# A change to a kernel

A Trainium2 kernel in raw Bass. Each change is traced through the code before it is run; then its result is given, and at the end why.

## The inputs

The reference program's inputs, by name, type and shape:

~~~text
x: float32 [32, 128, 32, 32]
L0_conv_gamma: float32 [128]
L0_conv_beta: float32 [128]
L0_conv_w_in: float32 [256, 128]
L0_conv_b_in: float32 [256]
L0_conv_w_ih: float32 [512, 256]
L0_conv_b_ih: float32 [512]
L0_conv_w_hh: float32 [512, 512]
L0_conv_b_hh: float32 [512]
L0_conv_w_out: float32 [128, 512]
L0_conv_b_out: float32 [128]
L0_ffn_router_w: float32 [128, 8]
L0_ffn_router_b: float32 [8]
L0_ffn_expert_w: float32 [8, 128, 128]
L0_ffn_expert_b: float32 [8, 128]
L1_conv_kernel: float32 [128, 9, 1, 128]
L1_conv_bias: float32 [128]
L1_ffn_W: float32 [128, 128]
L1_ffn_V: float32 [128, 128]
L1_ffn_gamma: float32 [128]
L1_ffn_beta: float32 [128]
~~~

## The kernel

This version passes the check below. Parts that the changes do not touch are left out, as marked.

~~~python
import concourse.bass as bass
from concourse import mybir
from contextlib import ExitStack
F32 = mybir.dt.float32
BF16 = mybir.dt.bfloat16
U32 = mybir.dt.uint32
ALU = mybir.AluOpType
ACT = mybir.ActivationFunctionType
B, C, HH, WW = 32, 128, 32, 32
L = HH * WW
STEPS = 4
TOK = STEPS * B
# ... lines 13 to 15 left out
RIN, RH = 256, 512
KI, KH = RIN // 128, RH // 128
NE = 8
TAPS, PAD = 9, 4
EPS_C, EPS_T, EPS_BN = 1e-6, 1e-5, 1e-5
# ... lines 21 to 33 left out
def metaformer(nc, x, w_inT, b_in, w_ihT, b_ih, w_hhT, b_hh, w_outT, b_out, gamma0, beta0,
# ... lines 35 to 37 left out
    with ctx:
        def sb(name, shape, dt=F32):
            return ctx.enter_context(nc.sbuf_tensor(name, shape, dt))
        def sem(name):
            return ctx.enter_context(nc.semaphore(name))
        X = sb("X", [128, B, L])
        XR = sb("XR", [128, 2, L])
        LROW = sb("LROW", [128, 2, WW, B])
        CI = sb("CI", [128, 2, B, WW])
# ... lines 47 to 51 left out
        WOUT = sb("WOUT", [128, KH, C])
        EW = sb("EW", [128, NE * C])
# ... lines 54 to 58 left out
        VT = sb("VT", [128, C])
        EB = sb("EB", [NE, C])
        RB = sb("RB", [128, NE])
        BIN = sb("BIN", [128, KI])
        ZB = sb("ZB", [128, KI])
# ... lines 64 to 77 stand in the diff
        R0 = sb("R0", [128, 1])
        R4 = sb("R4", [128, 1])
        SC0, SH0, SC1, SH1, TMP0, TMP1 = (sb(n, [128, 1]) for n in ("SC0", "SH0", "SC1", "SH1", "TMP0", "TMP1"))
        XIN = sb("XIN", [128, 2, TOK])
        TH = sb("TH", [128, KI, TOK])
        INP = sb("INP", [128, 2, KI, TOK])
        HTOK = sb("HTOK", [128, 128])
# ... lines 85 to 90 stand in the diff
        LC = sb("LC", [128, TOK])
        CC = sb("CC", [128, IMGS, WW + 2 * PAD])
        GP = sb("GP", [128, 128])
        GR = sb("GR", [128, NE])
# ... lines 95 to 102 left out
        ST1, ST2, ST3 = (sb(n, [128, 6]) for n in ("ST1", "ST2", "ST3"))
        MV1, MV2, MV3 = (sb(n, [128, 2]) for n in ("MV1", "MV2", "MV3"))
        V1, V2, V3, V0, V4 = (sb(n, [128, 1]) for n in ("V1", "V2", "V3", "V0", "V4"))
        R1, R2, R3 = (sb(n, [128, 1]) for n in ("R1", "R2", "R3"))
        bank = [ctx.enter_context(nc.psum_tensor(f"bank{i}", [128, 512], F32)) for i in range(8)]
        bPRE = bank[0:2]
        EPS_BANKS = [bank[2], bank[3]]
        bZ, bC, bT, bM = bank[4], bank[5], bank[6], bank[7]
        WXSF = WXS[:, :, :].rearrange("p t s -> p (t s)")
        BR = WXSF[0:1, 0:2 * RH].rearrange("p (a n) -> p a n", a=2)
        BHI = WXSF[0:1, 1024:1280].bitcast(BF16)
        BMID = WXSF[0:1, 1280:1536].bitcast(BF16)
# ... lines 115 to 135 stand in the diff
         r2_ready, xlt_ready, t23_ps, xl_sb, cc_ready, conv_ps, y_ready, t3c_ready, t4_ps, mv3_ready, r3_ready,
         l_tok, t5_ps, lc_sb, wx_ps, wxs, lrow, spilled, xr_ld) = (sem(n) for n in (
             "xin_ready", "z_ps", "th_ready", "inp_ready", "pre_ready", "tanh_done", "ht_ps", "h_sb", "o_ps", "tc_ready", "t1_ps",
             "rt_ps", "moe_ps", "mv1_ready", "r1_ready", "mx_ready", "e_ready", "g_ready", "gt_ps", "gt_sb",
             "acc_ps", "acc_sb", "comb_done", "mv2_ready", "r2_ready", "xlt_ready", "t23_ps", "xl_sb", "cc_ready",
             "conv_ps", "y_ready", "t3c_ready", "t4_ps", "mv3_ready", "r3_ready", "l_tok", "t5_ps", "lc_sb",
             "wx_ps", "wxs", "lrow", "spilled", "xr_ld"))
# ... lines 143 to 152 stand in the diff
                   (G0[:, :], gamma0), (B0[:, :], beta0), (G1[:, :], gamma1), (B1[:, :], beta1),
                   (BR[:, 0, :], b_ih), (BR[:, 1, :], b_hh), (RB[:, :], router_b.partition_broadcast(128))]
        W_LD = 16 * len(weights)
        sp_waits, pool_waits, dve_waits = sem("sp_waits"), sem("pool_waits"), sem("dve_waits")
        def wait_first(eng, s, value, count):
            eng.wait_ge(s, value)
            eng.sem_inc(count, 1)
        block = ctx.enter_context(nc.Block())
        def run(body):
            def over(eng):
                for p0, n in SEGS:
# ... lines 164 to 168 left out
                    else:
                        with eng.Fori(p0, p0 + n) as p:
                            pair(p, 2 * p0)
# ... lines 172 to 181 stand in the diff
                wait_first(sp, xr_ld, 16 * r, sp_waits)
                sp.dma_start(xr_row(r), x_row(r)).then_inc(xr_ld, 16)
            def xr_row(r):
                return XR[:, bass.ds(r & 1, 1), :].rearrange("p a (b w) -> p (a b) w", b=B)
            def x_row(r):
                return x[:, :, bass.ds(some_row(r) * WW, WW)].rearrange("b c w -> c b w")
            def spill(r):
                wait_first(sp, lrow, PER_ROW * (r + 1), sp_waits)
# ... lines 190 to 196 stand in the diff
                xr_load(r)
            with sp.Fori(0, HH - 4) as r:
                spill(r)
                wait_first(sp, tc_ready, PER_ROW * (r + 3), sp_waits)
                xr_load(r + 4)
            for r in range(HH - 4, HH):
                spill(r)
                if r == HH - 4:
                    wait_first(sp, tc_ready, GROUPS, sp_waits)
            wait_first(sp, spilled, 16 * (HH + 2), sp_waits)
            def lr_load(r):
                wait_first(sp, lr_ld, 16 * r, sp_waits)
                sp.dma_start(XR[:, bass.ds(r & 1, 1), :].rearrange("p a n -> p (a n)"),
                             lt_rows[bass.ds(some_row(r), 1), :, :].rearrange("r c n -> (r c) n")).then_inc(lr_ld, 16)
            lr_load(0)
            lr_load(1)
            def four_rows(q, loads):
                for u in range(loads):
                    wait_first(sp, wx2_ps, 16 * q + 4 * u + 4, sp_waits)
                    lr_load(q * 4 + u + 2)
                wait_first(sp, added, 8 * q + 8, sp_waits)
                sp.dma_start(out[:, :, bass.ds((q & 7) * 4 * WW, 4 * WW)].rearrange("b c l -> c b l"),
                             X[:, :, bass.ds((q & 7) * 4 * WW, 4 * WW)]).then_inc(stored, 16)
# ... lines 220 to 222 left out
            wait_first(sp, stored, 16 * (HH // 4), sp_waits)
        @block.gpsimd
        def _(pool):
            own = [0]
            def link(ins):
# ... lines 228 to 250 stand in the diff
            nc.gpsimd.memset(V2[:, :], 0.0).then_inc(spilled, 16)
            pool.wait_ge(mv0_ready, 1)
            rstd(R0, V0, MV0, EPS_BN, r0_ready)
# ... lines 254 to 257 left out
            pool.wait_ge(norm_done, 64)
            gather(0, 0)
            pool.wait_ge(ys_zero, 1)
            def slot(i, s, on, nxt):
                q, l, n, o = i - LAG["conv"], i - LAG["ln"], i - LAG["put"], i - LAG["moe"]
                if "conv" in on:
# ... lines 264 to 268 left out
                    pool.wait_ge(y_ready, q)
                    b0 = (q & (PER_ROW - 1)) * IMGS
                    row = (q >> 3) & (HH - 1)
                    nc.gpsimd.tensor_tensor(
                        CC[:, :, PAD:PAD + WW],
                        CI[:, :, :, :].rearrange("p a b w -> p (a b) w")[:, bass.ds((row & 1) * B + b0, IMGS), :],
                        Y[:, bass.ds(b0, IMGS), :], ALU.add).then_inc(cc_ready, 1)
# ... lines 276 to 296 stand in the diff
                    b0 = (q & (PER_ROW - 1)) * IMGS
                    row = (q >> 3) & (HH - 1)
                    here = X[:, bass.ds(b0, IMGS), bass.ds(row * WW, WW)]
                    t3 = T3C[:, :].rearrange("p (b w) -> p b w", b=IMGS)
                    nc.gpsimd.tensor_tensor(t3, here, Y[:, bass.ds(b0, IMGS), :], ALU.add).then_inc(t3c_ready, 1)
                    wait_first(pool, t3c_ready, q + 1, pool_waits)
                    nc.gpsimd.tensor_copy(here, t3).then_inc(x3_ready, 1)
                if "ln" in on:
                    pool.wait_ge(lc_sb, l + 1)
                    row = (l >> 3) & (HH - 1)
                    wait_first(pool, spilled, 16 * row + 16, pool_waits)
                    nc.gpsimd.tensor_copy(
                        LROW[:, :, :, :].rearrange("p a w b -> p (a w) b")[
                            :, bass.ds((row & 1) * WW, WW), bass.ds((l & (PER_ROW - 1)) * IMGS, IMGS)],
# ... lines 311 to 347 stand in the diff
                    if "rnn" in on:
                        act.wait_ge(pre_ready, STEPS * g + t + 1)
                        nc.scalar.activation(HTOK[:, :], bPRE[t % 2][:, 0:128], ACT.Tanh).then_inc(tanh_done, 1)
# ... lines 351 to 354 left out
                if "put" in on:
                    act.wait_ge(acc_ps, n + 1)
                    act.wait_ge(t23_ps, n)
                    nc.scalar.copy(ACC[:, :], bT[:, 0:C]).then_inc(acc_sb, 1)
                if "z" in on:
                    act.wait_ge(z_ps, i + 1)
                    act.wait_ge(inp_ready, i)
                    for k in range(KI):
                        last = nc.scalar.activation(TH[:, k, :], bZ[:, k * TOK:(k + 1) * TOK], ACT.Tanh,
                                                    bias=ZB[:, k:k + 1])
# ... lines 365 to 367 left out
                if "conv" in on:
                    act.wait_ge(conv_ps, q + 1)
                    nc.scalar.activation(Y[:, bass.ds((q & (PER_ROW - 1)) * IMGS, IMGS), :],
                                         bC[:, 0:TOK].rearrange("p (b w) -> p b w", b=IMGS), ACT.Relu,
                                         bias=CB[:, 0:1]).then_inc(y_ready, 1)
                if "moe" in on:
                    act.wait_ge(mx_ready, o + 1)
                    nc.scalar.activation(EX[:, :], MX[:, 0:1], ACT.Exp, scale=-1.0, bias=MX[:, 1:2]).then_inc(e_ready, 1)
                step(3)
                if "put" in on:
# ... lines 378 to 380 left out
                    nc.scalar.copy(
# ... lines 382 to 384 left out
                        bC[:, TOK:2 * TOK].rearrange("p (s b) -> p s b", s=STEPS)).then_inc(xl_sb, 1)
                if "moe" in on:
                    act.wait_ge(gt_ps, o + 1)
                    nc.scalar.copy(GT[:, :], bM[0:NE, 256:256 + TOK]).then_inc(gt_sb, 1)
                if "ln" in on:
                    act.wait_ge(t5_ps, l + 1)
# ... lines 391 to 408 stand in the diff
        @block.vector
        def _(dve):
            own = [0]
            def link(ins):
                own[0] += 1
                ins.then_inc(dve_own, 1)
                dve.wait_ge(dve_own, own[0])
            dve.wait_ge(w_ld, W_LD)
            link(nc.vector.tensor_tensor(BR[:, 0, :], BR[:, 0, :], BR[:, 1, :], ALU.add))
            link(nc.vector.tensor_copy(BHI[:, :], BR[:, 0, :]))
            link(nc.vector.tensor_tensor(BR[:, 1, :], BR[:, 0, :], BHI[:, :], ALU.subtract))
# ... lines 420 to 425 stand in the diff
            nc.vector.tensor_copy(EW[:, 512:1024], bank[1][:, :]).then_inc(ewc_sb, 1)
            dve.wait_ge(ewc_ps, 3)
# ... lines 428 to 446 stand in the diff
            link(nc.vector.tensor_tensor(SC0[:, :], G0[:, :], R0[:, :], ALU.mult))
            nc.vector.tensor_scalar(WINS[:, :], WIN[:, :], SC0[:, 0:1], None, ALU.mult)
            link(nc.vector.tensor_tensor(TMP0[:, :], MV0[:, 0:1], SC0[:, :], ALU.mult))
# ... lines 450 to 456 stand in the diff
                    dve.wait_ge(o_ps, o + 1)
                    dve.wait_ge(xr_ld, 16 * ((o >> 3) + 1))
                    dve.wait_ge(moe_ps, o)
                    src = XR[:, :, :].rearrange("p a (b w) -> p (a b) w", b=B)[
                        :, bass.ds(((o >> 3) & 1) * B, B), bass.ds((o & (PER_ROW - 1)) * STEPS, STEPS)]
                    nc.vector.scalar_tensor_tensor(
                        TC[:, :].rearrange("p (s b) -> p s b", s=STEPS), bM[:, 0:TOK].rearrange("p (s b) -> p s b", s=STEPS),
                        BOUT[:, 0:1], src.rearrange("p b s -> p s b"), ALU.add, ALU.add).then_inc(tc_ready, 1)
                if "z" in on:
                    dve.wait_ge(th_ready, i + 1)
                    for k in range(KI):
                        last = nc.vector.scalar_tensor_tensor(
# ... lines 469 to 506 stand in the diff
                                                   ALU.mult, ALU.add).then_inc(lg, 1)
                    wait_first(dve, lg, o + 1, dve_waits)
                    nc.vector.max(MX[:, :], LG[:, :]).then_inc(mx_ready, 1)
                    wait_first(dve, mx_ready, o + 1, dve_waits)
                    nc.vector.max_index(IX[:, :], MX[:, :], LG[:, :]).then_inc(gate, 1)
                    dve.wait_ge(gate, 5 * o + 1)
                    dve.wait_ge(e_ready, o + 1)
                    nc.vector.tensor_copy(IXF[:, :], IX[:, :])
                    nc.vector.tensor_scalar(DN[:, :], EX[:, :], 1.0, None, ALU.add).then_inc(gate, 1)
                    dve.wait_ge(gate, 5 * o + 2)
                    nc.vector.reciprocal(G_1[:, :], DN[:, :]).then_inc(gate, 1)
                    dve.wait_ge(gate, 5 * o + 3)
                    nc.vector.tensor_tensor(G_2[:, :], EX[:, :], G_1[:, :], ALU.mult)
                    nc.vector.tensor_scalar(GA[:, :], IOTA[:, :], IXF[:, 0:1], G_1[:, 0:1], ALU.is_equal, ALU.mult
                                            ).then_inc(gate, 1)
# ... lines 522 to 527 left out
                    nc.vector.tensor_scalar(GR[:, :], GP[:, 0:NE], R1[:, 0:1], None, ALU.mult).then_inc(gr_ready, 1)
                    dve.wait_ge(gr_ready, o + 1)
                if "wx" in on:
                    dve.wait_ge(wx_ps, w + 1)
                    nc.vector.bn_stats(WXS[:, bass.ds(w & (GROUPS - 1), 1), :].rearrange("p t s -> p (t s)"), bZ[:, 256:256 + TOK]
                                       ).then_inc(wxs, 1)
            run(slot)(dve)
            dve.wait_ge(wxs, GROUPS)
            nc.vector.bn_aggr(MV4[:, :], WXS[:, :, :].rearrange("p t s -> p (t s)")).then_inc(mv4_ready, 1)
            dve.wait_ge(r4_ready, 1)
            link(nc.vector.tensor_tensor(SC1[:, :], G1[:, :], R4[:, :], ALU.mult))
            nc.vector.tensor_scalar(FWS[:, :], FW[:, :], SC1[:, 0:1], None, ALU.mult).then_inc(fws_ready, 1)
            link(nc.vector.tensor_tensor(TMP1[:, :], MV4[:, 0:1], SC1[:, :], ALU.mult))
            link(nc.vector.tensor_tensor(SH1[:, :], B1[:, :], TMP1[:, :], ALU.subtract))
            dve.wait_ge(fwst_ps, 1)
# ... lines 543 to 608 stand in the diff
                            for j in range(KH):
                                last = mm(bPRE[t % 2][B * j:B * j + B, 0:128], H[:, ph, k, pt, :],
                                          WHH[:, k, j * 128:(j + 1) * 128], start=False, stop=(k == KH - 1),
                                          skip_group_check=True)
                        last.then_inc(pre_ready, 1)
                    if t < STEPS - 1 and "rnn" in on:
                        inputs(t + 1, 1 - s)
                    if t == STEPS - 1 and "z" in on:
                        pe.wait_ge(inp_ready, i + 1)
                        inputs(0, s)
                    if "rnn" in on:
                        pe.wait_ge(tanh_done, STEPS * g + t + 1)
                        nc.tensor.transpose(bPRE[t % 2][:, 128:256], HTOK[:, :], IDN[:, :]).then_inc(ht_ps, 1)
                step(0)
                if "put" in on:
                    pe.wait_ge(gt_sb, n + 1)
                    mm(bT[:, 0:C], GT[:, :], EB[:, :], start=False, stop=True, skip_group_check=True).then_inc(acc_ps, 1)
                if "moe" in on:
                    pe.wait_ge(h_sb, STEPS * (o + 1))
                    for k in range(KH):
                        last = mm(bM[:, 0:TOK], WOUT[:, k, :], H[:, s, k, :, :].rearrange("p s b -> p (s b)"),
                                  start=(k == 0), stop=(k == KH - 1))
                    last.then_inc(o_ps, 1)
# ... lines 632 to 638 stand in the diff
                    last.then_inc(z_ps, 1)
                step(1)
                if "ln" in on:
# ... lines 642 to 644 left out
                    nc.tensor.transpose(bT[:, 256:256 + C], T3C[:, :], IDN[:, :]).then_inc(t4_ps, 1)
                if "conv" in on:
                    pe.wait_ge(cc_ready, q + 1)
                    if "put" in on:
# ... lines 649 to 654 stand in the diff
                                  CC[:, :, k:k + WW], start=(k == 0), stop=(k == TAPS - 1))
                    return last
# ... lines 657 to 661 left out
                if "moe" in on:
                    pe.wait_ge(tc_ready, o + 1)
                    if "ln" in on:
                        pe.wait_ge(l_tok, l + 1)
                    nc.tensor.transpose(bT[:, 0:C], TC[:, :], IDN[:, :]).then_inc(t1_ps, 1)
                    mm(bM[:, 128:128 + NE], TC[:, :], RWC[:, :], start=True, stop=True).then_inc(rt_ps, 1)
                    if "put" in on:
                        pe.wait_ge(comb_done, n + 1)
                    for h in range(2):
                        last = mm(EPS_BANKS[h][:, :], TC[:, :], EW[:, 512 * h:512 * h + 512], start=True, stop=True)
                    last.then_inc(moe_ps, 1)
                if "wx" in on:
                    if "z" in on:
                        pe.wait_ge(inp_ready, i + 1)
                    pe.wait_ge(lc_sb, w + 1)
                    mm(bZ[:, 256:256 + TOK], FWT[:, :], LC[:, :], start=True, stop=True).then_inc(wx_ps, 1)
                step(3)
                if "put" in on:
                    pe.wait_ge(xlt_ready, n + 1)
                    if "conv" in on:
                        pe.wait_ge(y_ready, q + 1)
                    nc.tensor.transpose(bC[:, 0:C], ACC[:, :], IDN[:, :])
                    nc.tensor.transpose(bC[:, C:2 * C], XLT[:, :], IDN[:, :]).then_inc(t23_ps, 1)
                if "moe" in on:
# ... lines 686 to 720 stand in the diff
def kernel(x, L0_conv_gamma, L0_conv_beta, L0_conv_w_in, L0_conv_b_in, L0_conv_w_ih, L0_conv_b_ih, L0_conv_w_hh,
           L0_conv_b_hh, L0_conv_w_out, L0_conv_b_out, L0_ffn_router_w, L0_ffn_router_b, L0_ffn_expert_w,
# ... lines 723 to 733 left out
    ins = dict(
# ... lines 735 to 756 left out
~~~

## The check

Each version is built for the chip and then run in the instruction-level simulator with its race detector on. The run must end, and the outputs must be finite and agree with the reference within bounds. A version can fail by a data race, a semaphore race, a deadlock, NaN or inf, wrong values, a read of memory that it has not written, or a refusal by the build. The simulator fills memory that was never written with NaN and refuses most reads of bytes that still belong to an earlier tile. The race detector takes semaphore waits and drains, with what follows from them, as order. Queue order serves between TensorE's matmuls and transposes, except in the row-tile case below; on another engine it does not order a compute instruction's write after an earlier compute instruction's read, whatever the distance. It also counts as data races, when nothing orders them, two engines on one PSUM bank and 32-partition quadrant, reads included; two matmuls from different row tiles of one tiling mode into one bank and quadrant; and two Pool instructions in which different Q7 cores both read or both write the same 16 partitions, the cores being counted from each operand's start partition. A wait on an engine's compute instruction covers its earlier compute instructions. Most reads of SBUF or PSUM bytes last written under another tensor's name are refused, padding included.

## Change 1, to the kernel above

~~~diff
--- before.py
+++ after.py
@@ -64,14 +64,15 @@
         BOUT = sb("BOUT", [128, 1])
         CB = sb("CB", [128, 1])
         G0, B0, G1, B1 = (sb(n, [128, 1]) for n in ("G0", "B0", "G1", "B1"))
-        BX = sb("BX", [128, RH], BF16)
-        ONES = sb("ONES", [128, B], BF16)
+        BX = sb("BX", [3 * KH, 128], BF16)
+        SEL = sb("SEL", [3 * KH, KH * B], BF16)
         IDN = sb("IDN", [128, 128])
-        MEANW = sb("MEANW", [128, 128])
+        STX = sb("STX", [128, 2, 4, 6])
+        MVX = sb("MVX", [128, 4, 4, 2])
+        VX, RX, NX = (sb(n, [128, 4, 4]) for n in ("VX", "RX", "NX"))
         CEN = sb("CEN", [128, 128])
         IOTA = sb("IOTA", [128, NE])
-        EPS = sb("EPS", [128, 1])
-        NHALF = sb("NHALF", [128, 1])
+        NHALF = sb("NHALF", [128, 4])
         WXS = sb("WXS", [128, GROUPS, 6])
         MV0 = sb("MV0", [128, 2])
         MV4 = sb("MV4", [128, 2])
@@ -85,6 +86,7 @@
         H = sb("H", [128, 2, KH, STEPS, B])
         TC = sb("TC", [128, TOK])
         ACC = sb("ACC", [128, C])
+        ACC2 = sb("ACC2", [128, C])
         XLT = sb("XLT", [128, C])
         LTOK = sb("LTOK", [128, C])
         T3C = sb("T3C", [128, TOK])
@@ -115,21 +117,20 @@
         BLO = TH[0:1, :, :].rearrange("p k n -> p (k n)").bitcast(BF16)
         STAT0 = H[:, 0, :, :, :].rearrange("p k s b -> p (k s b)")[:, 0:64 * 6].rearrange("p (t s) -> p t s", s=6)
         FWS, FWST = T3C, LC
-        SQ = CI[:, :, :, :].rearrange("p a b w -> p (a b w)").rearrange("p (u n) -> p u n", u=4)
-        SD = LROW[:, :, :, :].rearrange("p a w b -> p (a w b)").rearrange("p (u n) -> p u n", u=4)
-        RS = XR[:, :, :].rearrange("p a n -> p (a n)").rearrange("p (u n) -> p u n", u=4)
+        XS = CI[:, :, :, :].rearrange("p a b w -> p (a b w)").rearrange("p (u n) -> p u n", u=4)
+        XT = LROW[:, :, :, :].rearrange("p a w b -> p (a w b)").rearrange("p (u n) -> p u n", u=4)
         EWRAW = Y[:, :, :].rearrange("p b w -> p (b w)")
         XF = X[:, :, :].rearrange("p b l -> p (b l)")
         YS = Y[:, :, :].rearrange("p b w -> p (b w)").rearrange("p (w b) -> p w b", w=WW)
-        x_ld = [sem(f"x_ld{i}") for i in range(8)]
+        x_ld = [sem(f"x_ld{i}") for i in range(4)]
         w_ld = sem("w_ld")
         b3_ld = sem("b3_ld")
         consts = sem("consts")
         pool_own, dve_own = sem("pool_own"), sem("dve_own")
-        (xc_ps, sq_ready, var_ps, sd_ready, norm_done, ewc_ps, ewc_sb, mv0_ready, r0_ready, zb_ps, sh0_ready,
-         zb_ready, bx_zero, ys_zero, fwt_ps, fwt_sb) = (sem(n) for n in (
-             "xc_ps", "sq_ready", "var_ps", "sd_ready", "norm_done", "ewc_ps", "ewc_sb", "mv0_ready", "r0_ready",
-             "zb_ps", "sh0_ready", "zb_ready", "bx_zero", "ys_zero", "fwt_ps", "fwt_sb"))
+        (tin_ps, mvx_ready, rx_ready, xt_ready, tout_ps, x_ready, norm_done, ewc_ps, ewc_sb, mv0_ready, r0_ready, zb_ps, sh0_ready,
+         zb_ready, ys_zero, fwt_ps, fwt_sb) = (sem(n) for n in (
+             "tin_ps", "mvx_ready", "rx_ready", "xt_ready", "tout_ps", "x_ready", "norm_done", "ewc_ps", "ewc_sb", "mv0_ready", "r0_ready",
+             "zb_ps", "sh0_ready", "zb_ready", "ys_zero", "fwt_ps", "fwt_sb"))
         b_split, b_rows = sem("b_split"), sem("b_rows")
         (xin_ready, z_ps, th_ready, inp_ready, pre_ready, tanh_done, ht_ps, h_sb, o_ps, tc_ready, t1_ps, rt_ps, moe_ps,
          mv1_ready, r1_ready, mx_ready, e_ready, g_ready, gt_ps, gt_sb, acc_ps, acc_sb, comb_done, mv2_ready,
@@ -143,10 +144,11 @@
         (mv4_ready, r4_ready, fws_ready, fwst_ps, fwst_sb, lr_ld, wx2_ps, pre2, y2, added, stored) = (
             sem(n) for n in ("mv4_ready", "r4_ready", "fws_ready", "fwst_ps", "fwst_sb", "lr_ld", "wx2_ps", "pre2",
                              "y2", "added", "stored"))
-        (pv1, pv2, pv3, x3_ready, comb, st1, st2, st3, lg, gate, gr_ready, rs_own, xn_own) = (sem(n) for n in (
-            "pv1", "pv2", "pv3", "x3_ready", "comb", "st1", "st2", "st3", "lg", "gate", "gr_ready", "rs_own", "xn_own"))
+        stx = sem("stx")
+        (pv1, pv2, pv3, x3_ready, comb, st1, st2, st3, lg, gate, gr_ready, px1, px2) = (sem(n) for n in (
+            "pv1", "pv2", "pv3", "x3_ready", "comb", "st1", "st2", "st3", "lg", "gate", "gr_ready", "px1", "px2"))
         SEGS = segments()
-        HB = B // 2
+        MARGIN = 3 * B
         weights = [(WHH[:, :, :], w_hhT), (WIH[:, :, :], w_ihT), (WIN[:, :], w_inT), (WOUT[:, :, :], w_outT),
                    (EWRAW, expert_w), (RW[:, :], router_w), (CW[:, :], conv_w), (FW[:, :], ffn_w), (VT[:, :], ffn_vT),
                    (EB[:, :], expert_b), (BIN[:, :], b_in), (BOUT[:, :], b_out), (CB[:, :], conv_b),
@@ -172,10 +174,16 @@
             return over
         @block.sync
         def _(sp):
-            nb = B // len(x_ld)
-            for i in range(len(x_ld)):
-                sp.dma_start(X[:, nb * i:nb * i + nb, :],
-                             x[nb * i:nb * i + nb, :, :].rearrange("b c l -> c b l")).then_inc(x_ld[i], 16)
+            def x_chunk(k, u, first=False):
+                if not first:
+                    wait_first(sp, tin_ps, (k - 1) * 4 + u + 1, sp_waits)
+                sp.dma_start(XS[:, u, :], x[bass.ds((k & 15) * 2 + u // 2, 1), :, 512 * (u % 2):512 * (u % 2) + 512
+                                            ].rearrange("b c l -> (b c) l")).then_inc(x_ld[u], 16)
+            for u in range(4):
+                x_chunk(0, u, first=True)
+            with sp.Fori(1, 16) as k:
+                for u in range(4):
+                    x_chunk(k, u)
             def some_row(r):
                 return r & (HH - 1)
             def xr_load(r):
@@ -190,7 +198,6 @@
                 wait_first(sp, spilled, 16 * (r + 2), sp_waits)
                 sp.dma_start(lt_rows[bass.ds(some_row(r), 1), :, :].rearrange("r c n -> (r c) n"),
                              LROW[:, bass.ds(r & 1, 1), :, :].rearrange("p a w b -> p (a w b)")).then_inc(spilled, 16)
-            wait_first(sp, norm_done, 64, sp_waits)
             for r in range(4):
                 if r >= 2:
                     wait_first(sp, tc_ready, PER_ROW * (r - 1), sp_waits)
@@ -228,23 +235,36 @@
                 own[0] += 1
                 ins.then_inc(pool_own, 1)
                 pool.wait_ge(pool_own, own[0])
-            nc.gpsimd.memset(MEANW[:, :], 1.0 / C).then_inc(consts, 1)
-            nc.gpsimd.memset(EPS[:, :], EPS_C).then_inc(consts, 1)
             link(nc.gpsimd.memset(IDN[:, :], 0.0))
-            link(nc.gpsimd.affine_select(out=IDN[:, :], in_=IDN[:, :], compare_op=ALU.not_equal, fill=1.0, base=0,
-                                         pattern=[[-1, 128]], channel_multiplier=1))
+            nc.gpsimd.affine_select(out=IDN[:, :], in_=IDN[:, :], compare_op=ALU.not_equal, fill=1.0, base=0,
+                                    pattern=[[-1, 128]], channel_multiplier=1).then_inc(consts, 1)
+            pool.wait_ge(consts, 1)
             nc.gpsimd.tensor_scalar(CEN[:, :], IDN[:, :], -1.0 / C, None, ALU.add).then_inc(consts, 1)
             for e in range(NE):
                 nc.gpsimd.memset(IOTA[:, e:e + 1], float(e)).then_inc(consts, 1)
-            nc.gpsimd.memset(ONES[:, :], 1.0).then_inc(consts, 1)
-            nc.gpsimd.memset(BX[:, :], 0.0).then_inc(bx_zero, 1)
+            link(nc.gpsimd.memset(SEL[:, :], 1.0))
+            link(nc.gpsimd.affine_select(out=SEL[:, :], in_=SEL[:, :], compare_op=ALU.is_ge, fill=0.0, base=0,
+                                         pattern=[[-3, KH], [0, B]], channel_multiplier=1))
+            nc.gpsimd.affine_select(out=SEL[:, :], in_=SEL[:, :], compare_op=ALU.is_ge, fill=0.0, base=2,
+                                    pattern=[[3, KH], [0, B]], channel_multiplier=-1).then_inc(consts, 1)
             nc.gpsimd.memset(CC[:, :, :], 0.0).then_inc(consts, 1)
             nc.gpsimd.memset(GP[:, :], 0.0).then_inc(consts, 1)
             nc.gpsimd.memset(H[:, 1, :, :, :], 0.0).then_inc(consts, 1)
             link(nc.gpsimd.memset(NHALF[:, :], -0.5))
             def rstd(r, v, mv, eps, ready):
                 link(nc.gpsimd.tensor_scalar(v[:, :], mv[:, 1:2], eps, None, ALU.add))
-                nc.gpsimd.tensor_tensor(r[:, :], v[:, :], NHALF[:, :], ALU.pow).then_inc(ready, 1)
+                nc.gpsimd.tensor_tensor(r[:, :], v[:, :], NHALF[:, 0:1], ALU.pow).then_inc(ready, 1)
+            with pool.Fori(0, 16) as k:
+                for u in range(4):
+                    t = k * 4 + u
+                    wait_first(pool, mvx_ready, t + 1, pool_waits)
+                    nc.gpsimd.tensor_scalar(VX[:, u, :], MVX[:, u, :, 1], EPS_C, None, ALU.add).then_inc(px1, 1)
+                    pool.wait_ge(px1, t + 1)
+                    nc.gpsimd.tensor_tensor(RX[:, u, :], VX[:, u, :], NHALF[:, :], ALU.pow).then_inc(px2, 1)
+                    pool.wait_ge(px2, 2 * t + 1)
+                    nc.gpsimd.tensor_tensor(VX[:, u, :], MVX[:, u, :, 0], RX[:, u, :], ALU.mult).then_inc(px2, 1)
+                    wait_first(pool, px2, 2 * t + 2, pool_waits)
+                    nc.gpsimd.tensor_scalar(NX[:, u, :], VX[:, u, :], -1.0, None, ALU.mult).then_inc(rx_ready, 1)
             pool.wait_ge(ewc_sb, 3)
             nc.gpsimd.memset(Y[:, :, :], 0.0).then_inc(ys_zero, 1)
             nc.gpsimd.memset(V3[:, :], 0.0).then_inc(spilled, 16)
@@ -276,21 +296,21 @@
                 if "z" in nxt:
                     wait_first(pool, z_ps, i, pool_waits)
                     gather(i + 1, 1 - s)
-                if "put" in on:
-                    wait_first(pool, mv2_ready, n + 1, pool_waits)
-                    nc.gpsimd.tensor_scalar(V2[:, :], MV2[:, 1:2], EPS_C, None, ALU.add).then_inc(pv2, 1)
-                    pool.wait_ge(pv2, n + 1)
-                    nc.gpsimd.tensor_tensor(R2[:, :], V2[:, :], NHALF[:, :], ALU.pow).then_inc(r2_ready, 1)
                 if "ln" in on:
                     wait_first(pool, mv3_ready, l + 1, pool_waits)
                     nc.gpsimd.tensor_scalar(V3[:, :], MV3[:, 1:2], EPS_T, None, ALU.add).then_inc(pv3, 1)
                     pool.wait_ge(pv3, l + 1)
-                    nc.gpsimd.tensor_tensor(R3[:, :], V3[:, :], NHALF[:, :], ALU.pow).then_inc(r3_ready, 1)
+                    nc.gpsimd.tensor_tensor(R3[:, :], V3[:, :], NHALF[:, 0:1], ALU.pow).then_inc(r3_ready, 1)
+                if "put" in on:
+                    wait_first(pool, mv2_ready, n + 1, pool_waits)
+                    nc.gpsimd.tensor_scalar(V2[:, :], MV2[:, 1:2], EPS_C, None, ALU.add).then_inc(pv2, 1)
+                    pool.wait_ge(pv2, n + 1)
+                    nc.gpsimd.tensor_tensor(R2[:, :], V2[:, :], NHALF[:, 0:1], ALU.pow).then_inc(r2_ready, 1)
                 if "moe" in on:
                     wait_first(pool, mv1_ready, o + 1, pool_waits)
                     nc.gpsimd.tensor_scalar(V1[:, :], MV1[:, 1:2], EPS_T, None, ALU.add).then_inc(pv1, 1)
                     pool.wait_ge(pv1, o + 1)
-                    nc.gpsimd.tensor_tensor(R1[:, :], V1[:, :], NHALF[:, :], ALU.pow).then_inc(r1_ready, 1)
+                    nc.gpsimd.tensor_tensor(R1[:, :], V1[:, :], NHALF[:, 0:1], ALU.pow).then_inc(r1_ready, 1)
                 if "conv" in on:
                     pool.wait_ge(y_ready, q + 1)
                     pool.wait_ge(t4_ps, q)
@@ -311,37 +331,35 @@
                         LC[:, :].rearrange("p (b w) -> p w b", b=IMGS)).then_inc(lrow, 1)
             run(slot)(pool)
             pool.wait_ge(x3_ready, GROUPS)
-            for hf in range(2):
-                nc.gpsimd.memset(YS[:, WW - 1, hf * HB:(hf + 1) * HB], 0.0).then_inc(y2, 1)
+            nc.gpsimd.memset(YS[:, WW - 1, :], 0.0).then_inc(y2, 1)
             pool.wait_ge(mv4_ready, 1)
             rstd(R4, V4, MV4, EPS_BN, r4_ready)
         @block.scalar
         def _(act):
             for dst, src in weights:
                 act.dma_start(dst, src).then_inc(w_ld, 16)
-            act.wait_ge(consts, 3)
-            for seg in range(8):
-                with act.Fori(seg * 2, seg * 2 + 2) as k:
-                    def square(u):
-                        act.wait_ge(xc_ps, k * 4 + u + 1)
-                        nc.scalar.activation(SQ[:, u, :], bank[u][:, :], ACT.Square).then_inc(sq_ready, 1)
-                    def sd(u):
-                        act.wait_ge(var_ps, k * 4 + u + 1)
-                        nc.scalar.activation(SD[:, u, :], bank[4 + u][:, :], ACT.Sqrt, bias=EPS[:, 0:1]
-                                             ).then_inc(sd_ready, 1)
-                    square(0)
-                    square(1)
-                    sd(0)
-                    square(2)
-                    sd(1)
-                    square(3)
-                    sd(2)
-                    sd(3)
+            with act.Fori(0, 16) as k:
+                def normed(u):
+                    act.wait_ge(rx_ready, k * 4 + u + 1)
+                    for j in range(4):
+                        last = nc.scalar.activation(XT[:, u, j * 128:(j + 1) * 128], bank[u][:, j * 128:(j + 1) * 128],
+                                                    ACT.Identity, scale=RX[:, u, j:j + 1], bias=NX[:, u, j:j + 1])
+                    last.then_inc(xt_ready, 1)
+                def evict(u):
+                    act.wait_ge(tout_ps, k * 4 + u + 1)
+                    nc.scalar.copy(XF[:, bass.ds(((k & 15) * 4 + u) * 512, 512)], bank[4 + u][:, :]).then_inc(x_ready, 1)
+                normed(0)
+                normed(1)
+                evict(0)
+                normed(2)
+                evict(1)
+                normed(3)
+                evict(2)
+                evict(3)
             act.wait_ge(b_split, 1)
-            act.wait_ge(bx_zero, 1)
-            act.dma_start(BX[0:1, :], BHI[:, :]).then_inc(b_rows, 16)
-            act.dma_start(BX[1:2, :], BMID[:, :]).then_inc(b_rows, 16)
-            act.dma_start(BX[2:3, :], BLO[:, :]).then_inc(b_rows, 16)
+            for j in range(KH):
+                for part, src in enumerate((BHI, BMID, BLO)):
+                    act.dma_start(BX[3 * j + part:3 * j + part + 1, :], src[:, j * 128:(j + 1) * 128]).then_inc(b_rows, 16)
             def slot(i, s, on, nxt):
                 g, o, n, q, l = i - 1, i - LAG["moe"], i - LAG["put"], i - LAG["conv"], i - LAG["ln"]
                 def step(t):
@@ -391,18 +409,17 @@
                     if "wx" in on:
                         act.wait_ge(wx_ps, l)
                         act.wait_ge(lrow, l)
-                    nc.scalar.copy(LC[:, :], bZ[:, 384:384 + TOK]).then_inc(lc_sb, 1)
+                    nc.scalar.copy(LC[:, :], bC[:, 2 * C:3 * C]).then_inc(lc_sb, 1)
             run(slot)(act)
             act.wait_ge(fwst_sb, 1)
             def row(r, first=False):
                 for w in range(WW):
                     if w % 16 == 15 and not (first and w == 15):
                         act.wait_ge(added, 2 * r + w // 16)
-                    for hf in range(2):
-                        act.wait_ge(pre2, 2 * (WW * r + w) + hf + 1)
-                        nc.scalar.activation(YS[:, w, hf * HB:(hf + 1) * HB],
-                                             bank[2 * (w // 16) + hf][:, (w % 16) * HB:(w % 16 + 1) * HB], ACT.Sigmoid,
-                                             bias=SH1[:, 0:1]).then_inc(y2, 1)
+                    act.wait_ge(pre2, WW * r + w + 1)
+                    at = MARGIN + (w % 8) * B
+                    nc.scalar.activation(YS[:, w, :], bank[w // 8][:, at:at + B], ACT.Sigmoid, bias=SH1[:, 0:1]
+                                         ).then_inc(y2, 1)
             row(0, first=True)
             with act.Fori(1, HH) as r:
                 row(r)
@@ -420,6 +437,29 @@
             link(nc.vector.tensor_copy(BMID[:, :], BR[:, 1, :]))
             link(nc.vector.tensor_tensor(BR[:, 0, :], BR[:, 1, :], BMID[:, :], ALU.subtract))
             nc.vector.tensor_copy(BLO[:, :], BR[:, 0, :]).then_inc(b_split, 1)
+            with dve.Fori(0, 16) as k:
+                def over_channels(u):
+                    dve.wait_ge(tin_ps, k * 4 + u + 1)
+                    for j in range(4):
+                        last = nc.vector.bn_stats(STX[:, u % 2, j, :], bank[u][:, j * 128:(j + 1) * 128])
+                    last.then_inc(stx, 1)
+                    wait_first(dve, stx, k * 4 + u + 1, dve_waits)
+                    for j in range(4):
+                        last = nc.vector.bn_aggr(MVX[:, u, j, :], STX[:, u % 2, j, :])
+                    last.then_inc(mvx_ready, 1)
+                def over_tokens(u):
+                    t = (k & 15) * 4 + u
+                    dve.wait_ge(x_ready, k * 4 + u + 1)
+                    nc.vector.bn_stats(STAT0[:, bass.ds(t, 1), :].rearrange("p t s -> p (t s)"),
+                                       XF[:, bass.ds(t * 512, 512)]).then_inc(norm_done, 1)
+                over_channels(0)
+                over_channels(1)
+                over_tokens(0)
+                over_channels(2)
+                over_tokens(1)
+                over_channels(3)
+                over_tokens(2)
+                over_tokens(3)
             dve.wait_ge(ewc_ps, 1)
             nc.vector.tensor_copy(EW[:, 0:512], bank[0][:, :]).then_inc(ewc_sb, 1)
             dve.wait_ge(ewc_ps, 2)
@@ -428,19 +468,6 @@
             nc.vector.tensor_copy(RWC[:, :], bank[2][:, 0:NE]).then_inc(ewc_sb, 1)
             dve.wait_ge(ewc_ps, 4)
             nc.vector.tensor_copy(FWT[:, :], bank[3][:, 0:C]).then_inc(ewc_sb, 1)
-            for seg in range(8):
-                with dve.Fori(seg * 2, seg * 2 + 2) as k:
-                    for u in range(4):
-                        t = k * 4 + u
-                        at = t & 63
-                        chunk = XF[:, bass.ds(at * 512, 512)]
-                        dve.wait_ge(sd_ready, t + 1)
-                        nc.vector.reciprocal(RS[:, u, :], SD[:, u, :]).then_inc(rs_own, 1)
-                        dve.wait_ge(rs_own, t + 1)
-                        nc.vector.tensor_tensor(chunk, bank[u][:, :], RS[:, u, :], ALU.mult).then_inc(xn_own, 1)
-                        dve.wait_ge(xn_own, t + 1)
-                        nc.vector.bn_stats(STAT0[:, bass.ds(at, 1), :].rearrange("p t s -> p (t s)"), chunk
-                                           ).then_inc(norm_done, 1)
             dve.wait_ge(norm_done, 64)
             nc.vector.bn_aggr(MV0[:, :], STAT0[:, :, :].rearrange("p t s -> p (t s)")).then_inc(mv0_ready, 1)
             dve.wait_ge(r0_ready, 1)
@@ -450,7 +477,7 @@
             nc.vector.tensor_tensor(SH0[:, :], B0[:, :], TMP0[:, :], ALU.subtract).then_inc(sh0_ready, 1)
             dve.wait_ge(zb_ps, 1)
             nc.vector.tensor_tensor(ZB[:, :], bank[7][:, 0:KI], BIN[:, :], ALU.add).then_inc(zb_ready, 1)
-            dve.wait_ge(consts, 15)
+            dve.wait_ge(consts, 14)
             def slot(i, s, on, nxt):
                 o, n, l, w = i - LAG["moe"], i - LAG["put"], i - LAG["ln"], i - LAG["wx"]
                 if "moe" in on:
@@ -469,38 +496,52 @@
                             INP[:, s, k, :], bZ[:, k * TOK:(k + 1) * TOK], ZB[:, k:k + 1], TH[:, k, :],
                             ALU.add, ALU.subtract)
                     last.then_inc(inp_ready, 1)
+                def experts(es):
+                    for e in es:
+                        src = EPS_BANKS[e // 4][:, (e % 4) * C:(e % 4 + 1) * C]
+                        acc = (ACC, ACC2)[e % 2]
+                        if e >= 2:
+                            dve.wait_ge(comb, NE * n + e - 1)
+                        if e == 1:
+                            ins = nc.vector.tensor_scalar(ACC2[:, :], src, GR[:, 1:2], None, ALU.mult)
+                        else:
+                            ins = nc.vector.scalar_tensor_tensor(acc[:, :], src, GR[:, e:e + 1], acc[:, :], ALU.mult, ALU.add)
+                        ins.then_inc(comb, 1)
                 if "put" in on:
                     dve.wait_ge(acc_sb, n + 1)
                     dve.wait_ge(moe_ps, n + 1)
-                    for e in range(NE):
-                        src = EPS_BANKS[e // 4][:, (e % 4) * C:(e % 4 + 1) * C]
-                        ins = nc.vector.scalar_tensor_tensor(ACC[:, :], src, GR[:, e:e + 1], ACC[:, :], ALU.mult, ALU.add)
-                        if e < NE - 1:
-                            ins.then_inc(comb, 1)
-                            dve.wait_ge(comb, (NE - 1) * n + e + 1)
-                    ins.then_inc(comb_done, 1)
+                    experts(range(0, 3))
+                if "ln" in on:
+                    dve.wait_ge(t4_ps, l + 1)
+                    nc.vector.bn_stats(ST3[:, :], bT[:, 256:256 + C]).then_inc(st3, 1)
+                if "put" in on:
+                    experts(range(3, 4))
+                if "ln" in on:
+                    wait_first(dve, st3, l + 1, dve_waits)
+                    nc.vector.bn_aggr(MV3[:, :], ST3[:, :]).then_inc(mv3_ready, 1)
+                if "put" in on:
+                    experts(range(4, NE))
+                    dve.wait_ge(comb, NE * n + NE)
+                    nc.vector.tensor_tensor(ACC[:, :], ACC[:, :], ACC2[:, :], ALU.add).then_inc(comb_done, 1)
+                if "ln" in on:
+                    dve.wait_ge(r3_ready, l + 1)
+                    nc.vector.tensor_scalar(LTOK[:, :], bT[:, 256:256 + C], MV3[:, 0:1], R3[:, 0:1],
+                                            ALU.subtract, ALU.mult).then_inc(l_tok, 1)
+                if "put" in on:
                     dve.wait_ge(comb_done, n + 1)
                     nc.vector.bn_stats(ST2[:, :], ACC[:, :]).then_inc(st2, 1)
                     wait_first(dve, st2, n + 1, dve_waits)
                     nc.vector.bn_aggr(MV2[:, :], ST2[:, :]).then_inc(mv2_ready, 1)
-                if "ln" in on:
-                    dve.wait_ge(t4_ps, l + 1)
-                    nc.vector.bn_stats(ST3[:, :], bT[:, 256:256 + C]).then_inc(st3, 1)
-                    wait_first(dve, st3, l + 1, dve_waits)
-                    nc.vector.bn_aggr(MV3[:, :], ST3[:, :]).then_inc(mv3_ready, 1)
-                if "put" in on:
-                    dve.wait_ge(r2_ready, n + 1)
-                    nc.vector.tensor_scalar(XLT[:, :], ACC[:, :], MV2[:, 0:1], R2[:, 0:1], ALU.subtract, ALU.mult
-                                            ).then_inc(xlt_ready, 1)
-                if "ln" in on:
-                    dve.wait_ge(r3_ready, l + 1)
-                    nc.vector.tensor_scalar(LTOK[:, :], bT[:, 256:256 + C], MV3[:, 0:1], R3[:, 0:1],
-                                            ALU.subtract, ALU.mult).then_inc(l_tok, 1)
                 if "moe" in on:
                     dve.wait_ge(t1_ps, o + 1)
                     nc.vector.bn_stats(ST1[:, :], bT[:, 0:C]).then_inc(st1, 1)
                     wait_first(dve, st1, o + 1, dve_waits)
                     nc.vector.bn_aggr(MV1[:, :], ST1[:, :]).then_inc(mv1_ready, 1)
+                if "put" in on:
+                    dve.wait_ge(r2_ready, n + 1)
+                    nc.vector.tensor_scalar(XLT[:, :], ACC[:, :], MV2[:, 0:1], R2[:, 0:1], ALU.subtract, ALU.mult
+                                            ).then_inc(xlt_ready, 1)
+                if "moe" in on:
                     dve.wait_ge(rt_ps, o + 1)
                     dve.wait_ge(r1_ready, o + 1)
                     nc.vector.scalar_tensor_tensor(LG[:, :], bM[:, 128:128 + NE], R1[:, 0:1], RB[:, :],
@@ -543,66 +584,70 @@
             nc.vector.tensor_copy(FWST[:, :], bank[7][:, 0:C]).then_inc(fwst_sb, 1)
             with dve.Fori(0, HH) as r:
                 for h in range(2):
-                    dve.wait_ge(y2, 2 * (WW * r + 16 * (h + 1)) + 2)
+                    dve.wait_ge(y2, WW * r + 16 * (h + 1) + 1)
                     here = X[:, :, bass.ds((r & (HH - 1)) * WW + 16 * h, 16)]
                     nc.vector.tensor_tensor(here, here, YS[:, 16 * h:16 * h + 16, :].rearrange("p w b -> p b w"),
                                             ALU.add).then_inc(added, 1)
         @block.tensor
         def _(pe):
             mm = nc.tensor.matmul
+            pe.wait_ge(consts, 1)
+            def four(k, first=False):
+                def tokens(u):
+                    pe.wait_ge(x_ld[u], 16 * (k + 1))
+                    if not first:
+                        pe.wait_ge(xt_ready, (k - 1) * 4 + u + 1)
+                    for j in range(4):
+                        last = nc.tensor.transpose(bank[u][:, j * 128:(j + 1) * 128], XS[:, u, j * 128:(j + 1) * 128],
+                                                   IDN[:, :])
+                    last.then_inc(tin_ps, 1)
+                def channels(u):
+                    pe.wait_ge(xt_ready, k * 4 + u + 1)
+                    if not first:
+                        pe.wait_ge(x_ready, (k - 1) * 4 + u + 1)
+                    for j in range(4):
+                        last = nc.tensor.transpose(bank[4 + u][:, j * 128:(j + 1) * 128], XT[:, u, j * 128:(j + 1) * 128],
+                                                   IDN[:, :])
+                    last.then_inc(tout_ps, 1)
+                tokens(0)
+                tokens(1)
+                channels(0)
+                tokens(2)
+                channels(1)
+                tokens(3)
+                channels(2)
+                channels(3)
+            four(0, first=True)
+            with pe.Fori(1, 16) as k:
+                four(k)
+            pe.wait_ge(norm_done, 64)
             pe.wait_ge(w_ld, W_LD)
-            pe.wait_ge(consts, 3)
+            pe.wait_ge(consts, 2)
             for h in range(2):
                 mm(bank[h][:, :], CEN[:, :], EWRAW[:, 512 * h:512 * h + 512], start=True, stop=True).then_inc(ewc_ps, 1)
             mm(bank[2][:, 0:NE], CEN[:, :], RW[:, :], start=True, stop=True).then_inc(ewc_ps, 1)
             nc.tensor.transpose(bank[3][:, 0:C], FW[:, :], IDN[:, :]).then_inc(ewc_ps, 1)
             pe.wait_ge(ewc_sb, 4)
-            def four(k, first=False):
-                    def centre(u):
-                        if not first:
-                            pe.wait_ge(norm_done, (k - 1) * 4 + u + 1)
-                        mm(bank[u][:, :], CEN[:, :], XF[:, bass.ds(((k * 4 + u) & 63) * 512, 512)],
-                           start=True, stop=True).then_inc(xc_ps, 1)
-                    def var(u):
-                        pe.wait_ge(sq_ready, k * 4 + u + 1)
-                        mm(bank[4 + u][:, :], MEANW[:, :], SQ[:, u, :], start=True, stop=True).then_inc(var_ps, 1)
-                    centre(0)
-                    centre(1)
-                    var(0)
-                    centre(2)
-                    var(1)
-                    centre(3)
-                    var(2)
-                    var(3)
-            pe.wait_ge(x_ld[0], 16)
-            four(0, first=True)
-            four(1)
-            for seg in range(1, 8):
-                pe.wait_ge(x_ld[seg], 16)
-                with pe.Fori(seg * 2, seg * 2 + 2) as k:
-                    four(k)
             pe.wait_ge(sh0_ready, 1)
             for k in range(KI):
                 last = mm(bank[7][:, k:k + 1], WIN[:, k * 128:(k + 1) * 128], SH0[:, 0:1], start=True, stop=True)
             last.then_inc(zb_ps, 1)
             pe.wait_ge(zb_ready, 1)
-            pe.wait_ge(b_rows, 48)
-            pe.wait_ge(consts, 15)
+            pe.wait_ge(b_rows, 16 * 3 * KH)
+            pe.wait_ge(consts, 14)
             def slot(i, s, on, nxt):
                 g, o, n = i - 1, i - LAG["moe"], i - LAG["put"]
                 q, l, w = i - LAG["conv"], i - LAG["ln"], i - LAG["wx"]
                 def inputs(t, par):
                     pre = bPRE[t % 2]
-                    for j in range(KH):
-                        mm(pre[B * j:B * j + B, 0:128], ONES[:, :], BX[:, j * 128:(j + 1) * 128], start=True,
-                           stop=False, skip_group_check=True)
+                    mm(pre[:, 0:128], SEL[:, :], BX[:, :], start=True, stop=False, skip_group_check=True)
                     for k in range(KI):
                         for j in range(KH):
                             mm(pre[B * j:B * j + B, 0:128], INP[:, par, k, t * B:(t + 1) * B],
                                WIH[:, k, j * 128:(j + 1) * 128], start=False, stop=False, skip_group_check=True)
                 def step(t):
                     if "rnn" in on:
-                        if t or i > 1 if isinstance(i, int) else True:
+                        if not (isinstance(i, int) and i == 1 and t == 0):
                             pe.wait_ge(h_sb, STEPS * g + t)
                         ph, pt = (s, STEPS - 1) if t == 0 else (1 - s, t - 1)
                         for k in range(KH):
@@ -632,7 +677,7 @@
                 if "z" in on:
                     pe.wait_ge(xin_ready, i + 1)
                     if "wx" in on:
-                        pe.wait_ge(lc_sb, w + 1)
+                        pe.wait_ge(wxs, w)
                     for k in range(KI):
                         last = mm(bZ[:, k * TOK:(k + 1) * TOK], WINS[:, k * 128:(k + 1) * 128], XIN[:, s, :],
                                   start=True, stop=True)
@@ -649,6 +694,8 @@
                         pe.wait_ge(xl_sb, n)
                     else:
                         pe.wait_ge(xl_sb, GROUPS)
+                    if "ln" in on:
+                        pe.wait_ge(lc_sb, l)
                 def taps(a, b):
                     for k in range(a, b):
                         last = mm(bC[:, 0:TOK].rearrange("p (b w) -> p b w", b=IMGS), CW[:, k * C:(k + 1) * C],
@@ -686,35 +733,35 @@
                     pe.wait_ge(g_ready, o + 1)
                     nc.tensor.transpose(bM[:, 256:256 + TOK], GP[:, :], IDN[:, :]).then_inc(gt_ps, 1)
                 if "ln" in on:
+                    if "put" not in on and "conv" in on:
+                        pe.wait_ge(y_ready, q + 1)
                     pe.wait_ge(l_tok, l + 1)
-                    if "wx" in on:
-                        pe.wait_ge(wxs, w + 1)
-                    if "z" in on:
-                        pe.wait_ge(inp_ready, i + 1)
-                    nc.tensor.transpose(bZ[:, 384:384 + TOK], LTOK[:, :], IDN[:, :]).then_inc(t5_ps, 1)
+                    nc.tensor.transpose(bC[:, 2 * C:3 * C], LTOK[:, :], IDN[:, :]).then_inc(t5_ps, 1)
             run(slot)(pe)
             pe.wait_ge(fws_ready, 1)
             nc.tensor.transpose(bank[7][:, 0:C], FWS[:, :], IDN[:, :]).then_inc(fwst_ps, 1)
             pe.wait_ge(fwst_sb, 1)
-            def inputs(r, h, hf):
+            def inputs(r, h):
                 pe.wait_ge(lr_ld, 16 * (r + 1))
-                src = XR[:, :, :].rearrange("p a (w b) -> p (a w) b", b=B)
-                mm(bank[2 * h + hf][:, 0:16 * HB].rearrange("p (w b) -> p w b", b=HB), FWST[:, :],
-                   src[:, bass.ds((r & 1) * WW + 16 * h, 16), hf * HB:(hf + 1) * HB],
+                mm(bank[h][:, MARGIN:MARGIN + 8 * B], FWST[:, :],
+                   XR[:, :, :].rearrange("p a n -> p (a n)")[:, bass.ds((r & 1) * L + 8 * B * h, 8 * B)],
                    start=True, stop=True, skip_group_check=True).then_inc(wx2_ps, 1)
-            inputs(0, 0, 0)
-            inputs(0, 0, 1)
+            inputs(0, 0)
+            inputs(0, 1)
             def row(r, last_row):
                 for w in range(WW):
-                    h, t = w // 16, w % 16
-                    for hf in range(2):
-                        pe.wait_ge(y2, 2 * (WW * r + w) + hf + 1)
-                        mm(bank[2 * h + hf][:, t * HB:(t + 1) * HB], VT[:, :], YS[:, (w - 1) % WW, hf * HB:(hf + 1) * HB],
-                           start=False, stop=True, skip_group_check=True).then_inc(pre2, 1)
-                        if w == 4 + 2 * hf:
-                            inputs(r, 1, hf)
-                        if w == 20 + 2 * hf and not last_row:
-                            inputs(r + 1, 0, hf)
+                    new = (w - 1) % WW
+                    old = min(new, 3)
+                    end = MARGIN + (w % 8 + 1) * B
+                    pe.wait_ge(y2, WW * r + w + 1)
+                    mm(bank[w // 8][:, end - (old + 1) * B:end], VT[:, :],
+                       YS[:, new - old:new + 1, :].rearrange("p w b -> p (w b)"),
+                       start=False, stop=True, skip_group_check=True).then_inc(pre2, 1)
+                    if w % 8 == 2:
+                        if w // 8 < 2:
+                            inputs(r, w // 8 + 2)
+                        elif not last_row:
+                            inputs(r + 1, w // 8 - 2)
             with pe.Fori(0, HH - 1) as r:
                 row(r, False)
             row(HH - 1, True)
~~~

### Trace

**Step 1. Hunks in order.**
- Tensors: BX becomes [12,128], SEL replaces ONES, and STX/MVX/VX/RX/NX/ACC2 are new. MEANW and EPS go. NHALF widens to 4 columns.
- Views and semaphores: XS on CI, XT on LROW, four `x_ld`, the new `tin_ps`…`x_ready` chain, `px1`/`px2`/`stx`, MARGIN = 96.
- SP: x arrives in 512-column chunks. The wait on `norm_done` before the XR loads goes.
- Pool: constants now total 14, a rstd loop of 64 chunks is added, and "ln" moves before "put". One memset of YS replaces two.
- ACT: normalize/evict loop, 12 bias DMAs, LC copied from `bC[:, 2 * C:3 * C]`, sigmoid on full-width columns.
- DVE: channel statistics loop, experts on two accumulators, reordered slot, new `y2` counts.
- PE: transposes in and out, one SEL matmul, T5 moved from bZ to bC, changed waits around bZ/bC, sliding-window final phase.

**Step 2. Does x loading hold?** Chunk t = 4k+u reads image 2k+u//2, half u%2, which is XF column 512t. For k=1, u=0, SP waits `tin_ps` ≥ 1 before overwriting XS[0]; for k=15, u=3 it waits ≥ 60. PE waits `x_ld[u]` ≥ 16(k+1), one DMA in flight per semaphore. XR no longer holds RS, so early XR loads meet no other user.

**Step 3. The normalization banks.** PE fills bank[u]; DVE reads it after `tin_ps`; Pool waits `mvx_ready`; ACT reads bank[u] after `rx_ready`. So the two readers are serialized. PE rewrites bank[u] after `xt_ready` for trip k−1. Bank 4+u goes PE, `tout_ps`, ACT, `x_ready`, PE. XT[u] is rewritten only after ACT's own wait on `tout_ps` in the previous trip's evict. These hold for k = 0, 1 and 15.

**Step 4. STX reuse on DVE.** over_channels(2) rewrites STX[0], which the u=0 `bn_aggr` read. Between them over_tokens(0) waits `x_ready`, which follows `xt_ready`, `rx_ready` and `mvx_ready` of u=0. The u=3 and next-trip cases use over_tokens(1), (2), (3) likewise. On Pool, VX is overwritten by the mean product only after `px2` ≥ 2t+1. RX is rewritten after `mvx_ready` of the next trip, behind PE's wait on `xt_ready`.

**Step 5. Constants and bias.** Increments: IDN 1, CEN 2, IOTA 10, SEL 11, CC 12, GP 13, H 14, which agrees with the waits for 1, 2 and 14. SEL[p, j, b] is one for 3j ≤ p ≤ 3j+2, so SELᵀ·BX gives row group j the sum of its three bias parts. All 12 rows of BX are written, and PE waits 192. The K=12 tile begins at partition 0, so no second row-tile position appears.

**Step 6. Experts.** e=2 waits `comb` ≥ 8n+1, so ACC from e=0 has landed; e=3 waits 8n+2. The sum waits 8n+8. ACC2 is rewritten by e=1 only after DVE's own wait on `comb_done`. Pool's order r3, r2, r1 matches DVE's production of mv3, mv2, mv1, and `t1_ps` needs only `l_tok` and `tc_ready`. No cycle shows.

**Step 7. Final phase.** w=0 writes columns 0:128 of bank 0 from YS[28..31]; only 96:128 is read. The others are margin, with bits cleared by the `start=True` input matmul. w=9 writes 32:160 of bank 1, re-adding to the column of w=8, already read because PE waited `y2` ≥ 32r+10. `y2` is 1 after the memset and 32r+w+2 after sigmoid w. Inputs to bank 0 for r+1 go out at w=18, long after its last read at w=7. `wx2_ps` still rises by 4 per row.

**Step 8. T5 in bC: what orders it against ACT's other reads of that bank?** With "put" on, PE issues
`nc.tensor.transpose(bC[:, C:2 * C], XLT[:, :], IDN[:, :]).then_inc(t23_ps, 1)`,
and ACT then copies `bC[:, TOK:2 * TOK]` and increments `xl_sb`. PE goes on: with "moe", `g_ready` ≥ o+1 and a transpose into bM; with "ln", the new lines
`if "put" not in on and "conv" in on: pe.wait_ge(y_ready, q + 1)`, then `pe.wait_ge(l_tok, l + 1)`, then the write of `bC[:, 2 * C:3 * C]`.

In a slot with put and ln on, the first wait is skipped. `l_tok` comes from DVE's LTOK, which precedes XLT itself, so it is met already. Neither mentions `xl_sb`.

**Step 9. Could `g_ready` cover it?** The printed DVE gate chain needs `e_ready`. ACT issues that Exp before `step(3)`, and the xl copy comes after it, so `e_ready` says nothing of the copy. Six DVE lines of the gate are left out and are not guessed at. PE's `step(3)` precedes `t23_ps`. The next wait on `xl_sb` is `pe.wait_ge(xl_sb, n)` before the following slot's taps, too late. In drain slots where moe has ended, not even `g_ready` stands between the two.

ACT reads columns 128:256 and PE writes 256:384: different bytes, one bank, all four quadrants. The Trainium skill's page on PSUM states that a TensorE write and a ScalarE read on one bank and quadrant collide even at disjoint columns. The access is therefore unordered; before the change T5 went to bZ, which ACT's xl copy does not touch.

**Step 10. The lost waits on bZ.** The old T5 waited `wxs` ≥ w+1. Now PE waits `wxs` only under "z". Consider the last slot if only wx is on: PE waits `lc_sb` ≥ 256 and writes `bZ[:, 256:256 + TOK]`. DVE's `bn_stats` for w=254 reads those columns after `wx_ps`. ACT's LC copy waits `wx_ps` and `lrow`, never `wxs`, so that read is not ordered before the write. While ln is on, `l_tok` covers DVE's earlier work. LAG is not printed, so this second place depends on the drain order.

**Step 11. The new lc_sb wait.** Conv taps wait `lc_sb` ≥ l, which orders the next conv write after the previous LC read. t23 follows those taps when conv is on. This closes the LC side only; the xl side stays open.

**Step 12. Weighing.** Normalization, bias, experts and the final phase trace through. T5 in bank 5 against ACT's xl copy has no ordering on the printed lines, in every slot with both put and ln. The bZ read in the drain is a second candidate of the same kind, met later. The forecast is a data race by PSUM bank conflict in bank 5.

Verdict before the run: it fails with a data race (chance of passing: 8 in 100).

### Result

The version failed with a data race.

~~~text
PsumBankConflict: PSUM bank conflict (core 0): Activation READ(bank5) and the earlier PE WRITE(bank5) both use PSUM bank 5, partitions 0-31, and nothing orders them: the earlier instruction is PE instruction #1950 and engine Activation is only synchronized with PE instructions through #1948.
Prior Instruction I-5036 :  PE Matmult wait:S[l_tok]>=1 out=[dt.float32@bank5_set+256:[[512, 128], [1, 128]]] in=[dt.float32@IDN_set:[[128, 128], [1, 128]], dt.float32@LTOK_set:[[128, 128], [1, 128]]] start_tensor_calc=True stop_tensor_calc=True is_transpose=True tile_size=(128, 128) tile_position=(0, 0)  update:S[t5_ps]++1
Current Instruction I-1639 : ACT TensorCopy wait:S[t23_ps]>=10 out=[dt.float32@X_set+36:[[32768, 128], [1, 4], [1024, 32]]] in=[dt.float32@bank5_set:[[512, 128], [1, 128]]] 
~~~

## Trying a fix

Step 8 found it: PE #1950 is T5 (`l_tok` ≥ 1, l = 0); ACT's `t23_ps` ≥ 10 copy (n = 9) reads columns 0:128, not step 8's xl columns. `xl_sb` ≥ n + 1 should cover both copies. Step 10's bZ slip is mended with `wxs` ≥ w.

~~~diff
--- before.py
+++ after.py
@@ -721,4 +721,6 @@
                     if "z" in on:
                         pe.wait_ge(inp_ready, i + 1)
+                    else:
+                        pe.wait_ge(wxs, w)
                     pe.wait_ge(lc_sb, w + 1)
                     mm(bZ[:, 256:256 + TOK], FWT[:, :], LC[:, :], start=True, stop=True).then_inc(wx_ps, 1)
@@ -734,5 +736,7 @@
                     nc.tensor.transpose(bM[:, 256:256 + TOK], GP[:, :], IDN[:, :]).then_inc(gt_ps, 1)
                 if "ln" in on:
-                    if "put" not in on and "conv" in on:
+                    if "put" in on:
+                        pe.wait_ge(xl_sb, n + 1)
+                    elif "conv" in on:
                         pe.wait_ge(y_ready, q + 1)
                     pe.wait_ge(l_tok, l + 1)
~~~

`xl_sb` reaches n + 1 after ACT's bank 5 copies, and ACT needs T5 only later, for LC, so no cycle is visible. In drain slots `wxs` ≥ w asks for the previous slot's `bn_stats` only. The left-out ACT and T4 waits and the lags remain the risk, as do the later drain and the final phase, which the failed run never reached. Chance of passing: 83 in 100.

The patched version passed the check.

The run confirms that waiting for `xl_sb` cures bank 5; it was not run on a chip. "`xl_sb` ≥ n + 1 should cover both copies" rests on left-out ACT lines, so it was a guess; the pass bears out the order. "n = 9" fits the message: `X_set+36` is 32 + 4, which is row 1 and the second group of four columns. T5 gives up its overlap with those copies, but stays in `bC`. The `wxs` edit was not tested alone, so step 10's slip is not proven. No further place shows.

## Why change 1 failed

The rule that decides is the check's, and the PSUM page's: two engines on one bank and quadrant conflict even at different columns. Before the change T5 went to `bZ`, which these copies do not touch. A chip would be harmed when the two overlap: the page measures a TensorE write against a ScalarE read at disjoint columns raising the collision error, and colliding readers mostly getting wrong data.

The trace in hindsight. The forecast was right, and step 8 decided it. Step 9 names "columns 128:256", the second copy; the message names the first. The missing order is the same.

Step 6, "`t1_ps` needs only `l_tok` and `tc_ready`", is false: PE's queue also passes earlier waits, such as `cc_ready`.

Step 10, "While ln is on, `l_tok` covers", is false as printed: the `l_tok` wait ahead of the wx matmul stands under `if "moe" in on`, and T5's own wait comes after that matmul. No run showed a fault there; the patched version adds `pe.wait_ge(wxs, w)` for slots without "z". Step 9 left the gate's hidden lines open; the failing run shows that they do not order this pair.

To carry over. When a matmul or transpose output moves to another PSUM bank, list every other engine's access to that bank in the quadrants written, and check that waits, or what follows from them, order each, even for different columns. The other engine's wait on a semaphore raised before the moved write, as `t23_ps` is here, does not order its access against that write.
